# A change to a kernel

A Trainium2 kernel in Tile for eight cores. Each change is traced through the code before it is run; then its result is given, and at the end why.

## The inputs

From the reference program:

~~~python
kernel_name = 'mk_sandwich_d1_jaxref_r8_a65bbf'
~~~

The reference program's inputs, by name, type and shape, before any split over the cores:

~~~text
L0_attn_x: bfloat16 [4, 512, 256]
L0_attn_Wq: bfloat16 [256, 256]
L0_attn_Wk: bfloat16 [256, 256]
L0_attn_Wv: bfloat16 [256, 256]
L0_attn_Wo: bfloat16 [256, 256]
L0_ffn_gate_w: bfloat16 [16, 256]
L0_ffn_expert_gate_up: bfloat16 [16, 352, 256]
L0_ffn_expert_down: bfloat16 [16, 256, 176]
L0_ffn_shared_gate_up: bfloat16 [1408, 256]
L0_ffn_shared_down: bfloat16 [256, 704]
L0_ffn_shared_gate_vec: bfloat16 [1, 256]
~~~

## The kernel

This version passes the check below. Parts that the changes do not touch are left out, as marked.

~~~python
import numpy as np
from concourse import mybir
import concourse.bass as bass
F16 = mybir.dt.float16
BF = mybir.dt.bfloat16
F32 = mybir.dt.float32
I32 = mybir.dt.int32
ACT = mybir.ActivationFunctionType
ALU = mybir.AluOpType
EPS = 1e-5
G8 = [list(range(8))]
NT = 28
def input_shard_spec():
    return {
        "L0_attn_x": (("core_a", "core_b"), None, None),
        "L0_ffn_expert_gate_up": (("core_a", "core_b", "hbm"), None, None),
        "L0_ffn_expert_down": (("core_a", "core_b", "hbm"), None, None),
    }
def _constants():
    ident = np.eye(128, dtype=np.float32)
    perm = np.zeros((128, 256), np.float32)
    for hd in range(8):
        for d in range(16):
            perm[16 * hd + d, 32 * hd + d] = 1.0
            if d % 2 == 0:
                perm[16 * hd + d + 1, 32 * hd + 16 + d] = -1.0
            else:
                perm[16 * hd + d - 1, 32 * hd + 16 + d] = 1.0
    r = np.arange(128)
# ... lines 30 to 41 left out
    for p in range(128):
        d = p % 32
        tab[p] = cos[:, d // 2] if d < 16 else sin[:, (d - 16) // 2]
    by_half = []
    for h in range(2):
# ... lines 47 to 50 left out
class _Plan:
    LAT = 0.17
    FREES = 30.0
    DUR_FREE = {"big": 3, "one": 1, "two": 1}
    def __init__(self):
        self.ops = []
    def add(self, eng, dur, fn, deps=(), alloc=None, free=None, at=0.0, bias=0.0):
        op = {"e": eng, "d": dur, "fn": fn, "deps": [d for d in deps if d is not None], "alloc": alloc, "free": free, "at": at, "b": bias, "i": len(self.ops)}
        self.ops.append(op)
        return op
    def order(self):
        ops = self.ops
        users = [[] for _ in ops]
        for o in ops:
            for d in o["deps"]:
                users[d["i"]].append(o)
        for o in reversed(ops):
            o["rank"] = o["d"] + o["b"] + max([u["rank"] + self.LAT for u in users[o["i"]]], default=0.0)
        busy = {}
        freed = {k: [0.0] * n for k, n in self.DUR_FREE.items()}
        taken = {k: 0 for k in self.DUR_FREE}
        left = list(ops)
        done = []
        while left:
            best = {}
            for o in left:
                if any("t1" not in d for d in o["deps"]):
                    continue
                t = max([o["at"], busy.get(o["e"], 0.0)] + [d["t1"] + (self.LAT if d["e"] != "P" or o["e"] != "P" else 0.0) for d in o["deps"]])
                k = o["alloc"]
                if k:
                    if taken[k] >= len(freed[k]):
                        continue
                    t = max(t, freed[k][taken[k]] + self.LAT)
                best.setdefault(o["e"], []).append((t, o))
            assert best, "no step can start"
            pick = None
            for e, c in best.items():
                t0 = min(t for t, _ in c)
                t, o = max(((t, o) for t, o in c if t <= t0 + 0.05), key=lambda x: (x[1]["rank"] + (self.FREES if x[1]["free"] else 0.0), -x[1]["i"]))
                if pick is None or t < pick[0]:
                    pick = (t, o)
            t, o = pick
            o["t0"], o["t1"] = t, t + o["d"]
            busy[o["e"]] = o["t1"]
            if o["alloc"]:
                taken[o["alloc"]] += 1
            if o["free"]:
                freed[o["free"]].append(o["t1"])
            left.remove(o)
            done.append(o)
        done.sort(key=lambda o: o["t0"])
        return done
def kernel(tc, ins, outs):
    nc = tc.nc
    ET = mybir.EngineType
    with tc.manual_schedule(engines={ET.PE, ET.Activation, ET.DVE}):
        _body(tc, nc, ins, outs)
SUM_LO, SUM_HI = 1e-25, 1e30
NEG = -3.0e38
def _body(tc, nc, ins, outs):
    ET = mybir.EngineType
    c1_np, c2_np, tab_np, hq_np = _constants()
    c1_d = nc.inline_tensor(c1_np, name="c1")
    c2_d = nc.inline_tensor(c2_np, name="c2")
    tab_d = nc.inline_tensor(tab_np, name="rope")
    hq_d = nc.inline_tensor(hq_np, name="rope_half")
    x_d = ins["L0_attn_x"]
    out_d = outs[0]
    with tc.sbuf_pool(name="sb", bufs=1) as sb, tc.sbuf_pool(name="wk", bufs=3) as wk, \
            tc.psum_pool(name="ps", bufs=1) as ps:
        def big(name):
            return ps.tile([128, 2, 512], F32, name=name, tag="big", bufs=3)
        def one(name, tag="one"):
            return ps.tile([128, 512], F32, name=name, tag=tag, bufs=1)
        nc.scalar.preload_act_table_set("natural_log_exp_and_others")
        xt = [sb.tile([128, 2, 256], BF, name="xt%d" % t) for t in range(2)]
        c1 = sb.tile([128, 384], F16, name="c1")
        c2 = sb.tile([128, 216], F16, name="c2")
        tab = sb.tile([128, 512], F16, name="tab")
        wn = {nm: sb.tile([128, 2, 256], BF, name="w" + nm) for nm in ("k", "q", "v", "o")}
        def load_x(t):
            nc.sync.dma_start(out=xt[t][:], in_=x_d[0, 256 * t:256 * t + 256, :].rearrange("(j p) d -> p j d", p=128))
        def load_w(nm, eng):
            eng.dma_start(out=wn[nm][:], in_=ins["L0_attn_W" + nm].rearrange("(b p) i -> p b i", p=128))
# ... lines 136 to 142 left out
        warm = sb.tile([128, 512], BF, name="warm")
        nc.vector.memset(warm[:], 0.0)
        pid = nc.sync.partition_id()
        h = nc.sync.snap(pid % 2)
        hq = sb.tile([128, 320], F16, name="hq")
        nc.sync.dma_start(out=hq[:], in_=hq_d[bass.ds(h, 1)].rearrange("o p c -> (o p) c"))
        dve_h = nc.vector.snap(nc.vector.partition_id() % 2)
        cnt = sb.tile([128, 2], F32, name="cnt")
        onec = sb.tile([128, 1], F32, name="onec")
        flag = sb.tile([1, 1], I32, name="flag")
        an = [sb.tile([128, 16, 32], F16, name="an%d" % t) for t in range(2)]
        aT = [sb.tile([128, 4, 128], F16, name="aT%d" % t) for t in range(2)]
        wop = sb.tile([128, 2, 16, 32], BF, name="wop")
# ... lines 156 to 159 left out
        VA = [sb.tile([128, 2, 16, 32], F16, name="VA%d" % t) for t in range(2)]
        eps = sb.tile([128, 1], F32, name="eps")
        nc.gpsimd.memset(eps[:], EPS)
        nc.gpsimd.dma_start(out=c2[:], in_=c2_d[:, :])
        for t in range(2):
            nc.vector.memset(VA[t][:, :, :, 16:32], 0.0)
            nc.vector.memset(VA[t][:, :, :, 16:17], 1.0)
        gnat = sb.tile([88, 8, 256], BF, name="gnat")
        snat = sb.tile([88, 2, 256], BF, name="snat")
        dnat = sb.tile([128, 2, 2, 176], BF, name="dnat")
        sdnat = sb.tile([128, 2, 96], BF, name="sdnat")
        xq = sb.tile([128, 2, 256], BF, name="xq")
        gw = sb.tile([17, 256], BF, name="gw")
# ... lines 173 to 182 left out
        GS = sb.tile([128, 16, 4, 6], BF, name="GS")
        GA = [sb.tile([128, 16, 4, 11], BF, name="GA%d" % i) for i in range(2)]
        D = [sb.tile([128, 256], BF, name="D%d" % i) for i in range(4)]
        nc.gpsimd.memset(GS[:, 8:16, :, 5], 0.0)
        dre = sb.tile([128, 2, 22, 2, 8], BF, name="dre")
# ... lines 188 to 192 left out
        T = {}
        pl = _Plan()
        add = pl.add
        GB = 25.0
        NSTIR = 0
        U = 1.0 / 2.0
        def pe(cols):
            return cols * U / 1000.0
        def wtile(shape, dt, name, bufs=3):
            return wk.tile(shape, dt, name=name, tag=name, bufs=bufs)
        kept = {}
        def ptile(shape, dt, name):
            if name not in kept:
                kept[name] = sb.tile(shape, dt, name=name)
            return kept[name]
        def rsqrt(var, key, dep):
            def s0():
                T[key, "v"] = ptile([128, 1], F32, "v_" + key)
                nc.vector.tensor_scalar(out=T[key, "v"][:], in0=var(), scalar1=EPS, scalar2=256.0, op0=ALU.add, op1=ALU.mult)
            def s1():
                T[key, 0] = ptile([128, 1], F32, "y0_" + key)
                nc.vector.tensor_scalar(out=T[key, 0][:].bitcast(I32), in0=T[key, "v"][:].bitcast(I32), scalar1=-0.5, scalar2=1597463007.0, op0=ALU.mult, op1=ALU.add)
            def sa(k):
                def f():
                    T[key, "a"] = ptile([128, 1], F32, "a%d_%s" % (k, key))
                    nc.vector.scalar_tensor_tensor(out=T[key, "a"][:], in0=T[key, k][:], scalar=T[key, "v"][:, 0:1], in1=T[key, k][:], op0=ALU.mult, op1=ALU.mult)
                return f
            def sy(k, c):
                def f():
                    T[key, k + 1] = ptile([128, 1], F32, "y%d_%s" % (k + 1, key))
                    nc.vector.scalar_tensor_tensor(out=T[key, k + 1][:], in0=T[key, "a"][:], scalar=c, in1=T[key, k][:], op0=ALU.subtract, op1=ALU.mult)
                return f
            o = add("V", 0.07, s0, [dep])
            o = add("V", 0.07, s1, [o])
            for k, c in ((0, 3.0), (1, 12.0)):
                o = add("V", 0.13, sa(k), [o])
                o = add("V", 0.07, sy(k, c), [o])
            return o
        def ln(src, key, deps):
            def s0():
                T[key, "bs"] = ptile([128, 6], F32, "bs_" + key)
                nc.vector.bn_stats(out=T[key, "bs"][:], in_=src())
            def s1():
                T[key, "mv"] = ptile([128, 2], F32, "mv_" + key)
                nc.vector.bn_aggr(out=T[key, "mv"][:], in_=T[key, "bs"][:])
            o = add("V", 0.335, s0, deps)
            o = add("V", 0.075, s1, [o])
            return rsqrt(lambda: T[key, "mv"][:, 1:2], key, o)
        xn = [sb.tile([128, 2, 256], F16, name="xn%d" % t) for t in range(2)]
        xnT = [sb.tile([128, 2, 256], F16, name="xnT%d" % t) for t in range(2)]
        wT = {nm: [sb.tile([128, 512], BF, name="wT%s%d" % (nm, i)) for i in range(2)] for nm in ("k", "q")}
        wvT = sb.tile([128, 2, 256], BF, name="wvT")
        KT = [[sb.tile([128, 2, 256], F16, name="KT%d%d" % (t, g)) for g in range(2)] for t in range(2)]
        QT = [sb.tile([128, 4, 128], F16, name="QT%d" % t) for t in range(2)]
        mv1 = [sb.tile([128, 2, 2], F32, name="mv1_%d" % t) for t in range(2)]
        QA = [sb.tile([128, 4, 128], F16, name="QA%d" % t) for t in range(2)]
        o_xnT = []
        for t in range(2):
            def stat(j, t=t):
                def f():
                    T["bsx", t, j] = wtile([128, 6], F32, "bs_x", 4)
                    nc.vector.bn_stats(out=T["bsx", t, j][:], in_=xt[t][:, j, :])
                return f
            def aggr(j, t=t):
                return lambda: nc.vector.bn_aggr(out=mv1[t][:, j, :], in_=T["bsx", t, j][:])
            def rs(t=t):
                lv = wtile([128, 2], F32, "lv", 2)
                nc.scalar.activation(out=lv[:], in_=mv1[t][:, :, 1], func=ACT.Ln, bias=eps[:, 0:1])
                T["rs", t] = wtile([128, 2], F32, "rsx", 2)
                nc.scalar.activation(out=T["rs", t][:], in_=lv[:], func=ACT.Exp, scale=-0.5)
            def app(j, t=t):
                return lambda: nc.vector.tensor_scalar(out=xn[t][:, j, :], in0=xt[t][:, j, :], scalar1=mv1[t][:, j, 0:1], scalar2=T["rs", t][:, j:j + 1],
                                                       op0=ALU.subtract, op1=ALU.mult)
            def xtr(t=t):
                T["xp", t] = big("xp")[:, 0, :].bitcast(F16)[:, 0:512].rearrange("p (a b) -> p a b", a=2)
                for jj in range(2):
                    for hh in range(2):
                        nc.tensor.transpose(T["xp", t][:, hh, 128 * jj:128 * jj + 128], xn[t][:, jj, 128 * hh:128 * hh + 128], ident)
            at = (2.4, 3.25)[t]
            st = [add("V", 0.335, stat(j), at=at) for j in range(2)]
            ag = [add("V", 0.075, aggr(j), [st[j]], bias=3.0) for j in range(2)]
            r = add("A", 0.45, rs, ag)
            ap = [add("V", 0.256, app(j), [r]) for j in range(2)]
            xp = add("P", pe(512), xtr, ap, alloc="big")
            o_xnT.append(add("V", 0.331, lambda t=t: nc.vector.tensor_copy(xnT[t][:], T["xp", t]), [xp], free="big"))
        o_wT = {}
        for nm in ("q", "k"):
            def mm(nm=nm):
                T["wp", nm] = big("wp")
                for ih in range(2):
                    for b in range(2):
                        nc.tensor.matmul(T["wp", nm][:, ih, 256 * b:256 * b + 256], lhsT=wn[nm][:, b, 128 * ih:128 * ih + 128], rhs=perm, start=True, stop=True)
            def cp(ih, nm=nm):
                return lambda: nc.scalar.copy(wT[nm][ih][:], T["wp", nm][:, ih, :])
            o = add("P", pe(1024), mm, at=(3.6 if nm == "q" else 4.0), alloc="big")
            c0 = add("A", 0.478, cp(0), [o])
            c1_ = add("A", 0.478, cp(1), [o, c0], free="big")
            o_wT[nm] = [c0, c1_]
        def wvm():
            T["wvp"] = one("wvp", "two")
            wvv = T["wvp"][:].bitcast(F16)
            for b in range(2):
                for ih in range(2):
                    nc.tensor.transpose(wvv[:, 256 * ih + 128 * b:256 * ih + 128 * b + 128], wn["v"][:, b, 128 * ih:128 * ih + 128].bitcast(F16), ident)
        o = add("P", pe(512), wvm, at=6.7, alloc="two", bias=30.0)
        o_wv = add("A", 0.478, lambda: nc.scalar.copy(wvT[:], T["wvp"][:].bitcast(BF)[:, 0:512].rearrange("p (a b) -> p a b", a=2)), [o], free="two")
        o_QT, o_KT, o_VA = [], [[], []], []
        def proj(nm, t):
            def half(hf_):
                def f():
                    if hf_ == 0:
                        T["pr", nm, t] = big(nm + "p")
                    for g in (2 * hf_, 2 * hf_ + 1):
                        for ih in range(2):
                            nc.tensor.matmul(T["pr", nm, t][:, g // 2, 256 * (g % 2):256 * (g % 2) + 256], lhsT=wT[nm][ih][:, 128 * g:128 * g + 128],
                                             rhs=xnT[t][:, ih, :], start=(ih == 0), stop=(ih == 1))
                return f
            a = add("P", pe(1024), half(0), o_wT[nm] + [o_xnT[t]], alloc="big")
            return add("P", pe(1024), half(1), [a])
        for t in range(2):
            def qmul(t=t):
                src = T["pr", "q", t][:].rearrange("p b (a c g) -> p g (b a) c", a=2, g=2)[:, bass.ds(dve_h, 1)].rearrange("p o a c -> p (o a) c")
                nc.vector.tensor_tensor(out=QA[t][:], in0=src, in1=hq[:, 128 * t:128 * t + 128].unsqueeze(1).to_broadcast([128, 4, 128]), op=ALU.mult)
            def qfold(t=t):
                T["qs", t] = one("qs")
                nc.tensor.matmul(T["qs", t][:], lhsT=fold, rhs=QA[t][:].rearrange("p a b -> p (a b)"), start=True, stop=True)
            def kmul(g, t=t):
                return lambda: nc.vector.tensor_tensor(out=KT[t][g][:], in0=T["pr", "k", t][:, g, :].rearrange("p (a c) -> p a c", a=2),
                                                       in1=tab[:, 256 * t:256 * t + 256].unsqueeze(1).to_broadcast([128, 2, 256]), op=ALU.mult)
            def vmm(t=t):
                T["vp", t] = one("vp")
                for j in range(2):
                    for ih in range(2):
                        nc.tensor.matmul(T["vp", t][:, 256 * j:256 * j + 256], lhsT=xnT[t][:, ih, 128 * j:128 * j + 128], rhs=wvT[:, ih, :], start=(ih == 0), stop=(ih == 1))
# ... lines 327 to 335 left out
        def shp():
            T["sp"] = one("sp_", "two")
            sv = T["sp"][:].bitcast(F16).rearrange("p (a b) -> p a b", a=2)
            for hh in range(2):
                for gu in range(2):
                    nc.tensor.transpose(sv[:, 0, 256 * hh + 88 * gu:256 * hh + 88 * gu + 88], snat[:, gu, 128 * hh:128 * hh + 128].bitcast(F16), ident[0:88, 0:88])
                nc.tensor.transpose(sv[0:96, 1, 128 * hh:128 * hh + 128], sdnat[:, hh, :].bitcast(F16), ident)
        def shc(hh):
            def f():
                ssrc = T["sp"][:].bitcast(BF).rearrange("p (a b) -> p a b", a=2)[:, 0, 256 * hh:256 * hh + 176].rearrange("p (g q) -> p g q", g=2)
                nc.vector.tensor_copy(GS[:, :, 2 * hh:2 * hh + 2, 0:5], ssrc[:, :, 0:80].rearrange("p g (m q) -> p q g m", m=5))
                nc.vector.tensor_copy(GS[:, 0:8, 2 * hh:2 * hh + 2, 5], ssrc[:, :, 80:88].rearrange("p g q -> p q g"))
            return f
        def shd():
            nc.vector.tensor_copy(D[3][0:96, :], T["sp"][:].bitcast(BF).rearrange("p (a b) -> p a b", a=2)[0:96, 1, 0:256])
# ... lines 351 to 354 left out
        def gph(hh):
            def f():
                T["gp", hh] = one("gp", "two")
                gv = T["gp", hh][:].bitcast(F16)
                for j in range(8):
                    nc.tensor.transpose(gv[:, 88 * j:88 * j + 88], gnat[:, j, 128 * hh:128 * hh + 128].bitcast(F16), p88)
            return f
        def gcp(grp, hh):
            def f():
                src = T["gp", hh][:].bitcast(BF)[:, 0:704].rearrange("p (j r e c) -> p r e j c", j=8, r=2, e=2)
                dst = GA[grp][:, :, 2 * hh:2 * hh + 2, :].rearrange("p (e j) g t -> p e j (g t)", e=2)
                nc.vector.tensor_copy(dst, src[:, grp])
            return f
# ... lines 368 to 373 left out
        def dcopy():
            for hh in range(2):
                nc.gpsimd.tensor_copy(dre[:, hh], dnat[:, hh].rearrange("p e (t j) -> p t e j", j=8))
        def dtr():
            T["dp"] = one("dp", "two")[:]
            dv = T["dp"].bitcast(F16)
            for gr in range(3):
                n = (128, 128, 96)[gr]
                for hh in range(2):
                    src = dre[:, hh].rearrange("p t e j -> p (t e j)")[:, 128 * gr:128 * gr + n].bitcast(F16)
                    nc.tensor.transpose(dv[0:n, 256 * gr + 128 * hh:256 * gr + 128 * hh + 128], src, ident)
            for hh in range(2):
                nc.tensor.transpose(dv[:, 768 + 32 * hh:768 + 32 * hh + 17], gw[:, 128 * hh:128 * hh + 128].bitcast(F16), ident[0:17, 0:17])
        def dcp(gr):
            n = (128, 128, 96)[gr]
            return lambda: nc.vector.tensor_copy(D[gr][0:n, :], T["dp"].bitcast(BF)[0:n, 256 * gr:256 * gr + 256])
        gwT = sb.tile([128, 2, 17], BF, name="gwT")
        o = add("G", 0.85, dcopy, at=6.4)
        o = add("P", pe(768), dtr, [o], alloc="two", bias=GB)
        def gwc():
            nc.vector.tensor_copy(gwT[:], T["dp"].bitcast(BF)[:, 768:832].rearrange("p (a b) -> p a b", a=2)[:, :, 0:17])
# ... lines 395 to 399 left out
        GSall = sb.tile([128, 8 * 16, 4, 6], BF, name="GSall")
        GAall = [sb.tile([128, 8 * 16, 4, 11], BF, name="GAall%d" % i) for i in range(2)]
        DS = sb.tile([128, 6, 256], BF, name="DS")
        DA = sb.tile([128, 8, 256], BF, name="DA")
        DB = sb.tile([128, 8, 256], BF, name="DB")
        DC = sb.tile([128, 6, 256], BF, name="DC")
        def send_weights():
            gpat = "R p c -> S p R c"
            dpat = "R (t p) f -> S (R p) t f"
            def gop(dst, src):
                return (dst[:].rearrange("p (r q) a t -> p r (q a t)", r=8), src[:].rearrange("p q a t -> p (q a t)"), gpat, dst)
            sends = [gop(GSall, GS), (DS[:], D[3][0:96, :], dpat, DS), gop(GAall[0], GA[0]), (DA[:], D[0][:], dpat, DA),
                     gop(GAall[1], GA[1]), (DB[:], D[1][:], dpat, DB), (DC[:], D[2][0:96, :], dpat, DC)]
            with tc.collective(replica_groups=G8, shared_outs=[s_[3][:] for s_ in sends], sems=7) as cc:
                incs = [cc.remote_dma_broadcast_einops(d, s_, remote_sem=cc.sems[i], repeat=pat, sizes={"p": 16} if pat is dpat else None) for i, (d, s_, pat, _) in enumerate(sends)]
                for i, s_ in enumerate(sends):
                    cc.wait_inc(cc.sems[i], incs[i], acquire=[s_[3][:]])
        nop = lambda: None
        x_GS = add("X", 2.1, nop, [o_GS])
# ... lines 419 to 425 left out
        def w_gu(t, k, hh):
            if t >= 22:
                return GSall[:, :, 2 * hh + k, t - 22]
            return GAall[t // 11][:, :, 2 * hh + k, t % 11]
        def w_d(t):
            if t >= 22:
                return DS[:, t - 22, :]
            return (DA, DB, DC)[t // 8][:, t % 8, :]
        def x_up(t):
            return x_GS if t >= 22 else (x_G0, x_G1)[t // 11]
        def x_down(t):
            return x_DS if t >= 22 else (x_DA, x_DB, x_DC)[t // 8]
        WoT = sb.tile([128, 4, 256], BF, name="WoT")
        def wpad():
            nc.gpsimd.tensor_copy(wop[:, :, :, 0:16], wn["o"][:].rearrange("p b (h d) -> p b h d", d=16))
        def wom():
            T["op"] = one("op_", "two")
            ov = T["op"][:].bitcast(F16)
            for b in range(2):
                for g in range(4):
                    nc.tensor.transpose(ov[:, 256 * g + 128 * b:256 * g + 128 * b + 128], wop[:, b, 4 * g:4 * g + 4, :].rearrange("p h d -> p (h d)").bitcast(F16), ident)
        def woc():
            nc.vector.tensor_copy(WoT[:].rearrange("p a b -> p (a b)"), T["op"][:].bitcast(BF))
        o = add("G", 0.85, wpad, at=7.3)
        o = add("P", 0.5, wom, [o], alloc="two", bias=10.0)
        o_wo = add("V", 0.66, woc, [o], free="two")
        NB = {0: (128, 64), 1: (128, 128, 128, 64)}
        W = {0: 192, 1: 448}
        def att_pair(t, i):
            g, pr = i // 2, i % 2
            def f():
                sx = T["sx", t, i] = big("sx")
                for kb in range(len(NB[t])):
                    n = NB[t][kb]
                    for j in range(2):
                        rows = slice(64 * pr + 32 * j, 64 * pr + 32 * j + 32)
                        nc.tensor.matmul(sx[:, j, 128 * kb:128 * kb + n], lhsT=KT[kb // 2][g // 2][rows, g % 2, 128 * (kb % 2):128 * (kb % 2) + 128], rhs=QT[t][rows, g, 128 - n:128],
                                         start=True, stop=True, tile_position=(64 * pr + 32 * j, 0))
            return f
        def att_exp(t, i):
            def f():
                px = T["px", t, i] = wtile([128, 2, W[t]], BF, "px%d" % t, 8)
                nc.scalar.activation(out=px[:], in_=T["sx", t, i][:, :, 0:W[t]], func=ACT.Exp)
            return f
        def att_mask(t, i):
            def f():
                px = T["px", t, i]
                vx = px[:, :, W[t] - 192:W[t]].rearrange("p i (a c) -> p i a c", c=64)[:, :, 0:3:2, :]
                nc.vector.tensor_tensor(out=vx, in0=vx, in1=mask.unsqueeze(1).unsqueeze(1).to_broadcast([128, 2, 2, 64]), op=ALU.mult)
            return f
        def att_pv(t, g):
            def f():
                if g == 0:
                    T["po", t] = one("po%d" % t)
                po = T["po", t]
                nb = len(NB[t])
                for kb in range(nb):
                    n = NB[t][kb]
                    for j in range(4):
                        hd = 4 * g + j
                        nc.tensor.matmul(po[32 * j:32 * j + 32, 128 * g + 128 - n:128 * g + 128], lhsT=VA[kb // 2][:, kb % 2, hd, :], rhs=T["px", t, hd // 2][:, j % 2, 128 * kb:128 * kb + n],
                                         start=(kb == 0), stop=(kb == nb - 1), skip_group_check=True, tile_position=(0, 32 * j))
            return f
        x1 = [sb.tile([128, 256], F32, name="x1_%d" % t) for t in range(2)]
        x1c = [sb.tile([128, 256], F32, name="x1c_%d" % t) for t in range(2)]
        xn2T = [sb.tile([128, 2, 128], F16, name="xn2T%d" % t) for t in range(2)]
        cwsg = [sb.tile([128, 2, 128], BF, name="cwsg%d" % t) for t in range(2)]
        o_x2, o_cw, o_x1c, o_po, o_exp, o_ok, o_res = [], [], [], [], [], [], {}
        def attention(t, prev):
            pvs = None
            for g in range(4):
                ms = []
                for i in (2 * g, 2 * g + 1):
                    deps = [o_QT[t], o_KT[0][g // 2]] + ([o_KT[1][g // 2]] if t else []) + [prev]
                    prev = add("P", (0.15, 0.35)[t], att_pair(t, i), deps, alloc="big", bias=(4.0, 0.0)[t])
                    e = add("A", (0.371, 0.798)[t], att_exp(t, i), [prev], free="big")
                    o_exp.append(e)
                    ms.append(add("V", 0.2, att_mask(t, i), [e]))
                pvs = add("P", (0.25, 0.5)[t], att_pv(t, g), ms + [o_VA[0]] + ([o_VA[1]] if t else []) + ([pvs] if pvs else []), alloc=(None if pvs else "one"))
            o_po.append(pvs)
            return prev
        def mid(t):
            key = "m%d" % t
            def n_1():
                T[key, "pT"] = wtile([128, 16, 32], F32, "pT", 2)
                nc.vector.transpose(out=T[key, "pT"][:].rearrange("p a b -> p (a b)"), in_=T["po", t][:])
            def n0():
                T[key, "rc"] = wtile([128, 16], F32, "rc", 2)
                nc.vector.reciprocal(out=T[key, "rc"][:], in_=T[key, "pT"][:, :, 16])
            def n1():
                nc.vector.tensor_tensor(out=an[t][:, :, 0:16], in0=T[key, "pT"][:, :, 0:16], in1=T[key, "rc"][:].unsqueeze(2).to_broadcast([128, 16, 16]), op=ALU.mult)
            def n4():
                nc.vector.transpose(out=aT[t][:].rearrange("p a b -> p (a b)"), in_=an[t][:].rearrange("p a b -> p (a b)"))
            def n2():
                T[key, "cl"] = wtile([128, 16], F32, "cl", 2)
                nc.vector.tensor_scalar(out=T[key, "cl"][:], in0=T[key, "pT"][:, :, 16], scalar1=SUM_LO, scalar2=SUM_HI, op0=ALU.max, op1=ALU.min)
            def n3():
                T[key, "eq"] = wtile([128, 16], F32, "eq", 2)
                nc.vector.scalar_tensor_tensor(out=T[key, "eq"][:], in0=T[key, "cl"][:], scalar=1.0, in1=T[key, "pT"][:, :, 16], op0=ALU.mult, op1=ALU.is_equal, accum_out=cnt[:, t:t + 1])
            o = ot = add("V", 0.66, n_1, [o_po[t]], free="one")
            o = add("V", 0.17, n0, [o])
            o = add("V", 0.335, n1, [o])
            o = add("V", 0.6, n4, [o])
            n = add("V", 0.1, n2, [ot])
            o_ok.append(add("V", 0.1, n3, [n]))
            return o
        def wo_ln(t, o):
            key = "m%d" % t
            first = len(pl.ops)
            def tr(src, name):
                def f():
                    T[key, name] = one("tp", "two")[:].bitcast(F16)
                    for kk in range(2):
                        nc.tensor.transpose(T[key, name][:, 128 * kk:128 * kk + 128], T[key, src][:, 128 * kk:128 * kk + 128], ident)
                return f
            def wo():
                T[key, "wo"] = one("wo", "two")
                for kk in range(4):
                    nc.tensor.matmul(T[key, "wo"][:, 0:256], lhsT=aT[t][:, kk, :], rhs=WoT[:, kk, :], start=(kk == 0), stop=(kk == 3))
            o = add("P", 0.85, wo, o + [o_wo], alloc="two", bias=(0.0, 12.0)[t])
            o = ln(lambda: T[key, "wo"][:, 0:256], "a" + key, [o])
            def res():
                nc.vector.scalar_tensor_tensor(out=x1[t][:], in0=T[key, "wo"][:, 0:256], scalar=T["a" + key, 2][:, 0:1], in1=xq[:, t, :], op0=ALU.mult, op1=ALU.add)
            o_res[t] = o = add("V", 0.396, res, [o], free="two")
            o = ln(lambda: x1[t][:], "b" + key, [o])
            def nrm():
                T[key, "xn2"] = ptile([128, 256], F16, "xn2_" + key)
                nc.vector.tensor_scalar(out=T[key, "xn2"][:], in0=x1[t][:], scalar1=T["b" + key, "mv"][:, 0:1], scalar2=T["b" + key, 2][:, 0:1], op0=ALU.subtract, op1=ALU.mult)
            o = add("V", 0.32, nrm, [o])
            o = add("P", pe(256), tr("xn2", "tp2"), [o], alloc="two")
            o = add("V", 0.2, lambda: nc.vector.tensor_copy(xn2T[t][:], T[key, "tp2"][:, 0:256].rearrange("p (a b) -> p a b", a=2)), [o], free="two")
            o_x2.append(o)
            def c0():
                T[key, "mr"] = ptile([128, 1], F32, "mr_" + key)
                nc.vector.tensor_tensor(out=T[key, "mr"][:], in0=T["a" + key, "mv"][:, 0:1], in1=T["a" + key, 2][:], op=ALU.mult)
            def c1f():
                nc.vector.tensor_scalar(out=x1c[t][:], in0=x1[t][:], scalar1=T[key, "mr"][:, 0:1], scalar2=None, op0=ALU.subtract)
            o = add("V", 0.07, c0, [o_res[t]])
            o_x1c.append(add("V", 0.263, c1f, [o]))
            return pl.ops[first:]
        def router(t, o):
            key = "m%d" % t
            def r0():
                T[key, "lg"] = one("lg", "two")
                for kk in range(2):
                    nc.tensor.matmul(T[key, "lg"][:, 0:17], lhsT=xn2T[t][:, kk, :], rhs=gwT[:, kk, :], start=(kk == 0), stop=(kk == 1))
            def r1():
                T[key, "l"] = wtile([128, 17], F32, "l", 2)
                nc.vector.tensor_copy(T[key, "l"][:], T[key, "lg"][:, 0:17])
            def r2():
                T[key, "m8"] = wtile([128, 8], F32, "m8", 2)
                nc.vector.max(out=T[key, "m8"][:], in_=T[key, "l"][:, 0:16])
            def r3():
                ls = T[key, "ls"] = wtile([128, 17], F32, "ls", 2)
                nc.vector.tensor_scalar(out=ls[:, 16:17], in0=T[key, "l"][:, 16:17], scalar1=-1.0, scalar2=None, op0=ALU.mult)
                nc.vector.tensor_scalar(out=ls[:, 0:16], in0=T[key, "l"][:, 0:16], scalar1=T[key, "m8"][:, 0:1], scalar2=None, op0=ALU.subtract)
            def r4():
                T[key, "e"] = wtile([128, 17], F32, "e", 2)
                nc.scalar.activation(out=T[key, "e"][:], in_=T[key, "ls"][:], func=ACT.Tanh, scale=0.5)
            def r5():
                m4 = T[key, "m4"] = wtile([128, 8], F32, "m4", 2)
                nc.vector.tensor_copy(m4[:, 0:4], T[key, "m8"][:, 0:4])
                nc.vector.memset(m4[:, 4:8], 3.0e38)
            def r6():
                T[key, "rl"] = wtile([128, 16], F32, "rl", 2)
                nc.vector.match_replace(out=T[key, "rl"][:], in_to_replace=T[key, "m4"][:], in_values=T[key, "l"][:, 0:16], imm_value=-3.0e38)
            def r7():
                T[key, "sel"] = wtile([128, 16], F32, "sel", 2)
                nc.vector.tensor_tensor(out=T[key, "sel"][:], in0=T[key, "rl"][:], in1=T[key, "l"][:, 0:16], op=ALU.not_equal)
            def r8():
                dn = T[key, "dn"] = wtile([128, 16], F32, "dn", 2)
                sg = T[key, "sg"] = wtile([128, 1], F32, "sg", 2)
                nc.vector.tensor_scalar(out=dn[:], in0=T[key, "e"][:, 0:16], scalar1=-1.0, scalar2=1.0, op0=ALU.mult, op1=ALU.add)
                nc.vector.tensor_scalar(out=sg[:], in0=T[key, "e"][:, 16:17], scalar1=-0.5, scalar2=0.5, op0=ALU.mult, op1=ALU.add)
            def r9():
                T[key, "rd"] = wtile([128, 16], F32, "rd", 2)
                nc.vector.reciprocal(out=T[key, "rd"][:], in_=T[key, "dn"][:])
            def r10():
                T[key, "ex"] = wtile([128, 16], F32, "ex", 2)
                nc.vector.scalar_tensor_tensor(out=T[key, "ex"][:], in0=T[key, "e"][:, 0:16], scalar=1.0, in1=T[key, "rd"][:], op0=ALU.add, op1=ALU.mult)
            def r11():
                T[key, "sgx"] = wtile([128, 128], F16, "sgx", 2)
                nc.vector.tensor_copy(T[key, "sgx"][:], T[key, "sg"][:].to_broadcast([128, 128]))
            def r12():
                T[key, "w"] = wtile([128, 16], F32, "w", 2)
                T[key, "sm"] = wtile([128, 1], F32, "sm", 2)
                nc.vector.scalar_tensor_tensor(out=T[key, "w"][:], in0=T[key, "sel"][:], scalar=1.0, in1=T[key, "ex"][:], op0=ALU.mult, op1=ALU.mult, accum_out=T[key, "sm"][:])
            def r13():
                T[key, "rr"] = wtile([128, 1], F32, "rr", 2)
                nc.vector.reciprocal(out=T[key, "rr"][:], in_=T[key, "sm"][:])
            def r14():
                T[key, "cwx"] = wtile([128, 128], F16, "cwx", 2)
                nc.vector.tensor_scalar(out=T[key, "cwx"][:].rearrange("p (e j) -> p e j", j=8), in0=T[key, "w"][:].unsqueeze(2).to_broadcast([128, 16, 8]),
                                        scalar1=T[key, "rr"][:, 0:1], scalar2=None, op0=ALU.mult)
            def r15():
                T[key, "cp"] = one("cp", "two")[:].bitcast(F16)
                nc.tensor.transpose(T[key, "cp"][:, 128:256], T[key, "sgx"][:], ident)
                nc.tensor.transpose(T[key, "cp"][:, 0:128], T[key, "cwx"][:], ident)
            o = add("P", 0.1, r0, o + [o_gw], alloc="two")
            o1 = add("V", 0.08, r1, [o], free="two")
            o2 = add("V", 0.085, r2, [o1])
            o = add("V", 0.2, r3, [o2])
            o4 = add("A", 0.108, r4, [o, o_exp[-1]])
            o5 = add("V", 0.14, r5, [o2])
            o5 = add("V", 0.085, r6, [o5])
            o5 = add("V", 0.085, r7, [o5])
            o8 = add("V", 0.145, r8, [o4])
            o = add("V", 0.17, r9, [o8])
            o = add("V", 0.085, r10, [o])
            o11 = add("V", 0.135, r11, [o8])
            o = add("V", 0.085, r12, [o, o5])
            o = add("V", 0.075, r13, [o])
            o = add("V", 0.196, r14, [o])
            o = add("P", 0.13, r15, [o, o11], alloc="two")
            o_cw.append(add("V", 0.2, lambda: nc.vector.tensor_copy(cwsg[t][:], T[key, "cp"][:, 0:256].rearrange("p (a b) -> p a b", a=2)), [o], free="two"))
        prev = attention(0, None)
        attention(1, prev)
        o_silu = add("A", 1.283, lambda: nc.scalar.preload_act_table_set("silu_and_others"), [o_exp[-1]], bias=30.0)
        n_0 = mid(0)
        n_1 = mid(1)
        steps = wo_ln(0, [n_0])
        def stir():
            w_ = big("stir")
            for b in range(2):
                nc.tensor.matmul(w_[:, b, :], lhsT=warm[:, 0:128], rhs=warm[:], start=True, stop=True)
        o = o_po[1]
        for _ in range(NSTIR):
            o = add("P", 0.5, stir, [o], alloc="big", free="big")
        def ck0():
            T["ck"] = one("ck", "two")
            for t in range(2):
                nc.tensor.matmul(T["ck"][0:1, 0:1], lhsT=cnt[:, t:t + 1], rhs=onec[:], start=(t == 0), stop=(t == 1))
        def ck1():
            nc.vector.tensor_scalar(out=flag[:], in0=T["ck"][0:1, 0:1], scalar1=-4096.0, scalar2=None, op0=ALU.add)
        o = add("P", 0.1, ck0, o_ok, alloc="two")
        o = add("V", 0.07, ck1, [o], free="two")
        def careful():
            nc.scalar.preload_act_table_set("natural_log_exp_and_others")
            M = sb.tile([128, 256], F32, name="M")
            mt = one("mt", "two")[:].bitcast(F16)
            nc.vector.memset(M[0:64, 128:256], NEG)
            nc.vector.memset(M[64:128, 0:128], 0.0)
            nc.tensor.transpose(mt[0:64, 0:128], mask, ident)
            nc.tensor.transpose(mt[64:128, 128:256], mask, ident, tile_position=(0, 64))
            for b in range(2):
                r, c = slice(64 * b, 64 * b + 64), slice(128 * b, 128 * b + 128)
                nc.vector.tensor_scalar(out=M[r, c], in0=mt[r, c], scalar1=-NEG, scalar2=NEG, op0=ALU.mult, op1=ALU.add)
            su = sb.tile([128, 2, 16], F32, name="su")
            mx = sb.tile([128, 2, 16], F32, name="mx")
            for t in range(2):
                nk = 256 * t + 256
                P = sb.tile([128, 16, nk], F16, name="P%d" % t, tag="P")
                for hd in range(16):
                    g, rows = hd // 4, slice(32 * (hd % 4), 32 * (hd % 4) + 32)
                    sc = one("sc")
                    for k in range(t + 1):
                        nc.tensor.matmul(sc[:, 256 * k:256 * k + 256], lhsT=QT[t][rows, g, :], rhs=KT[k][g // 2][rows, g % 2, :], start=True, stop=True, tile_position=(rows.start, 0))
                    sm = wtile([128, 512], F32, "c_s", 1)
                    if t:
                        nc.vector.tensor_copy(sm[:, 0:256], sc[:, 0:256])
                    nc.vector.tensor_tensor(out=sm[:, nk - 256:nk], in0=sc[:, nk - 256:nk], in1=M[:], op=ALU.add)
                    nc.vector.tensor_reduce(out=mx[:, t, hd:hd + 1], in_=sm[:, 0:nk], axis=mybir.AxisListType.X, op=ALU.max, negate=True)
                    nc.scalar.activation(out=P[:, hd, :], in_=sm[:, 0:nk], func=ACT.Exp, bias=mx[:, t, hd:hd + 1], accum_out=su[:, t, hd:hd + 1])
                nc.vector.reciprocal(out=su[:, t], in_=su[:, t])
                with tc.For_i(0, 16, iteration_sync="reg_based") as hd:
                    p1 = wtile([128, 512], F16, "c_p", 1)
                    nc.vector.tensor_copy(p1[:, 0:nk], P[:, bass.ds(hd, 1), :].rearrange("p o k -> p (o k)"))
                    v1 = wtile([128, 4, 16], F16, "c_v", 2)
                    for k in range(t + 1):
                        nc.vector.tensor_copy(v1[:, 2 * k:2 * k + 2, :], VA[k][:, :, bass.ds(hd, 1), 0:16].rearrange("p b o d -> p b (o d)"))
                    pt = one("pt", "two")[:].bitcast(F16)
                    for b in range(nk // 128):
                        nc.tensor.transpose(pt[:, 128 * b:128 * b + 128], p1[:, 128 * b:128 * b + 128], ident)
                    pT = wtile([128, 512], F16, "c_t", 1)
                    nc.vector.tensor_copy(pT[:, 0:nk], pt[:, 0:nk])
                    ov = one("ov", "two")
                    for b in range(nk // 128):
                        nc.tensor.matmul(ov[:, 0:16], lhsT=pT[:, 128 * b:128 * b + 128], rhs=v1[:, b, :], start=(b == 0), stop=(b == nk // 128 - 1))
                    s1 = wtile([128, 1], F32, "c_s1", 2)
                    nc.vector.tensor_copy(s1[:], su[:, t, bass.ds(hd, 1)])
                    dst = an[t][:, bass.ds(hd, 1), 0:16].rearrange("p o d -> p (o d)")
                    nc.vector.tensor_scalar(out=dst, in0=ov[:, 0:16], scalar1=s1[:, 0:1], scalar2=None, op0=ALU.mult)
            for t in range(2):
                at = one("c_at", "two")[:].bitcast(F16)
                for g in range(4):
                    nc.tensor.transpose(at[:, 128 * g:128 * g + 128], an[t][:, 4 * g:4 * g + 4, :].rearrange("p h d -> p (h d)"), ident)
                nc.vector.tensor_copy(aT[t][:].rearrange("p a b -> p (a b)"), at[:, 0:512])
            for s_ in steps:
                if s_.get("out"):
                    s_["fn"]()
            nc.scalar.preload_act_table_set("silu_and_others")
        def branch():
            v = nc.values_load(flag[0:1, 0:1], engines=mybir.ALL_ENGINES, skip_runtime_bounds_check_because="only compared with zero")
            with tc.If(v != 0, preferred_fallthrough_block=False):
                was = dict(T)
                careful()
                T.clear()
                T.update(was)
        o_if = add("B", 0.4, branch, [o, n_1, o_silu, o_res[0]])
        router(0, [o_if, o_x2[0]])
        steps1 = wo_ln(1, [n_1, o_if])
        router(1, [o_x2[1]])
        quads = [(22, 23, 24, 25), (26, 27, 0, 1)] + [tuple(range(2 + 4 * i, 6 + 4 * i)) for i in range(5)]
        def up(k):
            t, q = k // 7, quads[k % 7]
            def f():
                gu = T["gu", k] = big("gu")
                for b in range(2):
                    for ti, tile in enumerate(q):
                        for hh in range(2):
                            nc.tensor.matmul(gu[:, b, 128 * ti:128 * ti + 128], lhsT=w_gu(tile, b, hh), rhs=xn2T[t][:, hh, :], start=(hh == 0), stop=(hh == 1))
            return f
        def silu(k):
            def f():
                T["hs", k] = wtile([128, 512], BF, "hs", 12)
                nc.scalar.activation(out=T["hs", k][:], in_=T["gu", k][:, 0, :], func=ACT.Silu)
            return f
        def mul(k):
            def f():
                T["ht", k] = wtile([128, 4, 128], BF, "ht", 12)
                nc.vector.tensor_tensor(out=T["ht", k][:].rearrange("p a b -> p (a b)"), in0=T["gu", k][:, 1, :], in1=T["hs", k][:], op=ALU.mult)
            return f
        def scale(k, eng):
            t, qi = k // 7, k % 7
            def f():
                h2 = T["h2", k] = wtile([128, 4, 128], BF, "h2", 12)
                for (a, b, which) in (((0, 4, 1),), ((0, 2, 1), (2, 4, 0)))[qi] if qi < 2 else ((0, 4, 0),):
                    eng.tensor_tensor(out=h2[:, a:b, :], in0=T["ht", k][:, a:b, :], in1=cwsg[t][:, which, :].unsqueeze(1).to_broadcast([128, b - a, 128]), op=ALU.mult)
            return f
        def down(k):
            t, qi = k // 7, k % 7
            def f():
                if qi == 0:
                    T["y", t] = one("y%d" % t, ("one", "two")[t])
                for ti, tile in enumerate(quads[qi]):
                    nc.tensor.matmul(T["y", t][:, 0:256], lhsT=T["h2", k][:, ti, :], rhs=w_d(tile), start=(qi == 0 and ti == 0), stop=(qi == 6 and ti == 3))
            return f
        o_y = []
        pu = pd = None
        for k in range(14):
            t, q = k // 7, quads[k % 7]
            pu = add("P", pe(2048), up(k), [pu, o_send, o_if, o_x2[t]] + [x_up(i) for i in q], alloc="big")
            s_ = add("A", 0.478, silu(k), [pu, o_exp[-1]])
            m_ = add("V", 0.602, mul(k), [s_], free="big")
            if k >= 5 and k % 2 == 0:
                c_ = add("G", 1.15, scale(k, nc.gpsimd), [m_, o_cw[t], x_DC])
            else:
                c_ = add("V", 0.37, scale(k, nc.vector), [m_, o_cw[t]])
            pd = add("P", pe(1024), down(k), [pd, c_, o_send] + [x_down(i) for i in q], alloc=(("one", "two")[t] if k % 7 == 0 else None))
            if k % 7 == 6:
                o_y.append(pd)
        every = [sb.tile([128, 8, 256], BF, name="every%d" % t) for t in range(2)]
        def fin_norm(t, rs):
            def f():
                T["t0", t] = wtile([128, 256], F32, "t0", 2)
                nc.vector.tensor_scalar(out=T["t0", t][:], in0=T["y", t][:, 0:256], scalar1=T["f%d" % t, "mv"][:, 0:1], scalar2=rs()[:, 0:1], op0=ALU.subtract, op1=ALU.mult)
            return f
        def fin_out(t):
            def f():
                ob = wtile([128, 256], BF, "ob", 2)
                nc.vector.tensor_tensor(out=ob[:], in0=T["t0", t][:], in1=x1c[t][:], op=ALU.add)
                with tc.collective(replica_groups=G8, shared_outs=[every[t][:]], sems=1) as cc:
                    inc = cc.remote_dma_broadcast_einops(every[t][:], ob[:], remote_sem=cc.sems[0], repeat="R p f -> S p R f")
                    cc.wait_inc(cc.sems[0], inc, acquire=[every[t][:]])
                nc.sync.dma_start(out=out_d[:, :, :].rearrange("b (t p h) d -> t p b (h d)", t=2, h=2)[t],
                                  in_=every[t][:].rearrange("p (b h) d -> p b (h d)", h=2))
            return f
        o = ln(lambda: T["y", 0][:, 0:256], "f0", [o_y[0]])
        o = add("V", 0.33, fin_norm(0, lambda: T["f0", 2]), [o], free="one")
        add("V", 0.26, fin_out(0), [o, o_x1c[0]])
        o_ld = add("A", 1.283, lambda: nc.scalar.preload_act_table_set("natural_log_exp_and_others"), [s_])
        def fs0():
            T["f1", "bs"] = wtile([128, 6], F32, "bs_f1")
            nc.vector.bn_stats(out=T["f1", "bs"][:], in_=T["y", 1][:, 0:256])
        def fs1():
            T["f1", "mv"] = wtile([128, 2], F32, "mv_f1")
            nc.vector.bn_aggr(out=T["f1", "mv"][:], in_=T["f1", "bs"][:])
        def frs():
            lv = wtile([128, 1], F32, "lvf")
            nc.scalar.activation(out=lv[:], in_=T["f1", "mv"][:, 1:2], func=ACT.Ln, bias=eps[:, 0:1])
            T["f1", "rs"] = wtile([128, 1], F32, "rsf")
            nc.scalar.activation(out=T["f1", "rs"][:], in_=lv[:], func=ACT.Exp, scale=-0.5)
        o = add("V", 0.335, fs0, [o_y[1]])
        o = add("V", 0.075, fs1, [o])
        o = add("A", 0.45, frs, [o, o_ld])
        o = add("V", 0.33, fin_norm(1, lambda: T["f1", "rs"]), [o], free="two")
        add("V", 0.26, fin_out(1), [o, o_x1c[1]])
        wps = big("wps")
        for i in range(7):
            nc.tensor.matmul(wps[:, 0, :], lhsT=warm[:, 0:128], rhs=warm[:], start=True, stop=True)
        for o in pl.order():
            o["fn"]()
            o["out"] = True
~~~

## The check

Each version is built for the chip and then run in the instruction-level simulator with its race detector on. The run must end, and the outputs must be finite and agree with the reference within bounds. A version can fail by a data race, a semaphore race, a deadlock, NaN or inf, wrong values, a read of memory that it has not written, or a refusal by the build. The simulator fills memory that was never written with NaN and refuses most reads of bytes that still belong to an earlier tile. Tile gives a tile its slot at its first write; tiles of one tag take their slots in the order in which the code first writes them, while other ready work may be reordered; a deadlock over slots is found when the kernel is built.

## Change 1, to the kernel above

~~~diff
--- before.py
+++ after.py
@@ -76,6 +76,8 @@
             for o in left:
                 if any("t1" not in d for d in o["deps"]):
                     continue
+                if o["e"] == "B" and any(len(freed[k]) - n != taken[k] for k, n in self.DUR_FREE.items()):
+                    continue
                 t = max([o["at"], busy.get(o["e"], 0.0)] + [d["t1"] + (self.LAT if d["e"] != "P" or o["e"] != "P" else 0.0) for d in o["deps"]])
                 k = o["alloc"]
                 if k:
@@ -99,7 +101,6 @@
                 freed[o["free"]].append(o["t1"])
             left.remove(o)
             done.append(o)
-        done.sort(key=lambda o: o["t0"])
         return done
 def kernel(tc, ins, outs):
     nc = tc.nc
@@ -228,7 +229,14 @@
                 o = add("V", 0.13, sa(k), [o])
                 o = add("V", 0.07, sy(k, c), [o])
             return o
-        def ln(src, key, deps):
+        def rsqrt_act(var, key, dep):
+            def s0():
+                lv = ptile([128, 1], F32, "lv_" + key)
+                nc.scalar.activation(out=lv[:], in_=var(), func=ACT.Ln, bias=eps[:, 0:1])
+                T[key, 2] = ptile([128, 1], F32, "rs_" + key)
+                nc.scalar.activation(out=T[key, 2][:], in_=lv[:], func=ACT.Exp, scale=-0.5)
+            return add("A", 0.42, s0, [dep])
+        def ln(src, key, deps, act=False):
             def s0():
                 T[key, "bs"] = ptile([128, 6], F32, "bs_" + key)
                 nc.vector.bn_stats(out=T[key, "bs"][:], in_=src())
@@ -237,7 +245,7 @@
                 nc.vector.bn_aggr(out=T[key, "mv"][:], in_=T[key, "bs"][:])
             o = add("V", 0.335, s0, deps)
             o = add("V", 0.075, s1, [o])
-            return rsqrt(lambda: T[key, "mv"][:, 1:2], key, o)
+            return (rsqrt_act if act else rsqrt)(lambda: T[key, "mv"][:, 1:2], key, o)
         xn = [sb.tile([128, 2, 256], F16, name="xn%d" % t) for t in range(2)]
         xnT = [sb.tile([128, 2, 256], F16, name="xnT%d" % t) for t in range(2)]
         wT = {nm: [sb.tile([128, 512], BF, name="wT%s%d" % (nm, i)) for i in range(2)] for nm in ("k", "q")}
@@ -490,7 +498,7 @@
         x1c = [sb.tile([128, 256], F32, name="x1c_%d" % t) for t in range(2)]
         xn2T = [sb.tile([128, 2, 128], F16, name="xn2T%d" % t) for t in range(2)]
         cwsg = [sb.tile([128, 2, 128], BF, name="cwsg%d" % t) for t in range(2)]
-        o_x2, o_cw, o_x1c, o_po, o_exp, o_ok, o_res = [], [], [], [], [], [], {}
+        o_x2, o_cw, o_x1c, o_po, o_exp, o_ok, o_res, o_rs2 = [], [], [], [], [], [], {}, {}
         def attention(t, prev):
             pvs = None
             for g in range(4):
@@ -539,15 +547,16 @@
                         nc.tensor.transpose(T[key, name][:, 128 * kk:128 * kk + 128], T[key, src][:, 128 * kk:128 * kk + 128], ident)
                 return f
             def wo():
-                T[key, "wo"] = one("wo", "two")
+                T[key, "wo"] = one("wo", ("two", "one")[t])
                 for kk in range(4):
                     nc.tensor.matmul(T[key, "wo"][:, 0:256], lhsT=aT[t][:, kk, :], rhs=WoT[:, kk, :], start=(kk == 0), stop=(kk == 3))
-            o = add("P", 0.85, wo, o + [o_wo], alloc="two", bias=(0.0, 12.0)[t])
-            o = ln(lambda: T[key, "wo"][:, 0:256], "a" + key, [o])
+            o = add("P", 0.85, wo, o + [o_wo], alloc=("two", "one")[t], bias=(0.0, 12.0)[t])
+            o = ln(lambda: T[key, "wo"][:, 0:256], "a" + key, [o], t == 0)
             def res():
                 nc.vector.scalar_tensor_tensor(out=x1[t][:], in0=T[key, "wo"][:, 0:256], scalar=T["a" + key, 2][:, 0:1], in1=xq[:, t, :], op0=ALU.mult, op1=ALU.add)
-            o_res[t] = o = add("V", 0.396, res, [o], free="two")
-            o = ln(lambda: x1[t][:], "b" + key, [o])
+            o_res[t] = o = add("V", 0.396, res, [o], free=("two", "one")[t])
+            o = ln(lambda: x1[t][:], "b" + key, [o], t == 0)
+            o_rs2[t] = o
             def nrm():
                 T[key, "xn2"] = ptile([128, 256], F16, "xn2_" + key)
                 nc.vector.tensor_scalar(out=T[key, "xn2"][:], in0=x1[t][:], scalar1=T["b" + key, "mv"][:, 0:1], scalar2=T["b" + key, 2][:, 0:1], op0=ALU.subtract, op1=ALU.mult)
@@ -625,7 +634,7 @@
             o1 = add("V", 0.08, r1, [o], free="two")
             o2 = add("V", 0.085, r2, [o1])
             o = add("V", 0.2, r3, [o2])
-            o4 = add("A", 0.108, r4, [o, o_exp[-1]])
+            o4 = add("A", 0.108, r4, [o, o_silu])
             o5 = add("V", 0.14, r5, [o2])
             o5 = add("V", 0.085, r6, [o5])
             o5 = add("V", 0.085, r7, [o5])
@@ -640,17 +649,16 @@
             o_cw.append(add("V", 0.2, lambda: nc.vector.tensor_copy(cwsg[t][:], T[key, "cp"][:, 0:256].rearrange("p (a b) -> p a b", a=2)), [o], free="two"))
         prev = attention(0, None)
         attention(1, prev)
-        o_silu = add("A", 1.283, lambda: nc.scalar.preload_act_table_set("silu_and_others"), [o_exp[-1]], bias=30.0)
         n_0 = mid(0)
         n_1 = mid(1)
         steps = wo_ln(0, [n_0])
+        o_silu = add("A", 1.283, lambda: nc.scalar.preload_act_table_set("silu_and_others"), [o_exp[-1], o_rs2[0]], bias=30.0)
         def stir():
             w_ = big("stir")
-            for b in range(2):
-                nc.tensor.matmul(w_[:, b, :], lhsT=warm[:, 0:128], rhs=warm[:], start=True, stop=True)
+            nc.tensor.matmul(w_[:, 0, :], lhsT=warm[:, 0:128], rhs=warm[:], start=True, stop=True)
         o = o_po[1]
         for _ in range(NSTIR):
-            o = add("P", 0.5, stir, [o], alloc="big", free="big")
+            o = add("P", 0.3, stir, [o], alloc="big", free="big")
         def ck0():
             T["ck"] = one("ck", "two")
             for t in range(2):
@@ -713,7 +721,8 @@
             for s_ in steps:
                 if s_.get("out"):
                     s_["fn"]()
-            nc.scalar.preload_act_table_set("silu_and_others")
+            if o_silu.get("out"):
+                nc.scalar.preload_act_table_set("silu_and_others")
         def branch():
             v = nc.values_load(flag[0:1, 0:1], engines=mybir.ALL_ENGINES, skip_runtime_bounds_check_because="only compared with zero")
             with tc.If(v != 0, preferred_fallthrough_block=False):
@@ -721,7 +730,7 @@
                 careful()
                 T.clear()
                 T.update(was)
-        o_if = add("B", 0.4, branch, [o, n_1, o_silu, o_res[0]])
+        o_if = add("B", 0.4, branch, [o, n_1, o_res[0]])
         router(0, [o_if, o_x2[0]])
         steps1 = wo_ln(1, [n_1, o_if])
         router(1, [o_x2[1]])
@@ -765,7 +774,7 @@
         for k in range(14):
             t, q = k // 7, quads[k % 7]
             pu = add("P", pe(2048), up(k), [pu, o_send, o_if, o_x2[t]] + [x_up(i) for i in q], alloc="big")
-            s_ = add("A", 0.478, silu(k), [pu, o_exp[-1]])
+            s_ = add("A", 0.478, silu(k), [pu, o_silu])
             m_ = add("V", 0.602, mul(k), [s_], free="big")
             if k >= 5 and k % 2 == 0:
                 c_ = add("G", 1.15, scale(k, nc.gpsimd), [m_, o_cw[t], x_DC])
~~~

### Trace

1. Hunks in diff order.
 - `order()`: a "B" step is skipped unless `len(freed[k]) - n == taken[k]` for tags big, one and two.
 - `done.sort` is removed, so steps are emitted in pick order.
 - `rsqrt_act` is new: a ScalarE Ln, then Exp, with tiles `lv_<key>` and `rs_<key>`, [128,1] F32. `ln` gains `act`.
 - `o_rs2` is a new dict.
 - `wo_ln`: "wo" of t=1 moves from tag two to tag one; t=0 takes the ScalarE rsqrt in both its layer norms.
 - `r4` depends on `o_silu` instead of `o_exp[-1]`.
 - `o_silu` is created after `steps`, and also depends on `o_rs2[0]`.
 - `stir` is smaller.
 - `careful` ends with a silu preload only if `o_silu` was already emitted.
 - `o_if` loses `o_silu`.
 - `silu(k)` depends on `o_silu`.

2. Emission order. Does pick order emit a reader before its writer? A step is a candidate only when every dependency has "t1", which is set at its pick. So pick order is a topological order of the declared dependencies. For slots, `if taken[k] >= len(freed[k]): continue` lets an allocation be picked only after the freeing step has been picked. For "two", n=1: first trip taken=0, freed=1, allowed; second allocation needs freed=2, so the first tile's last reader has been emitted. With "big", n=3, the fourth allocation needs one free. On each engine `busy` already made pick order equal time order. Program order still has every release ahead of the next first write.

3. Can the guard starve "B" until `assert best` fires? The guard demands allocations equal to frees in all three tags. Steps independent of `o_if` include attention, projections, weight transposes, `ck`, and the t=0 chain of `wo_ln`. Printed pairs: "sx" freed by the exp, "po" by `n_1` (`free="one"`), "ck" by `ck1`, "wo" by `res`, "tp2" by its copy. The holders that live long, y0, y1, "gu", "lg", "cp" and wo of t=1, all come after `o_if` through `router`, `steps1` or `up`. So once the independent steps run out, each tag balances. The frees of qp, kp, qs and vp lie in left-out lines, but one-slot tags must balance there for later users such as y0 to get a slot; for big this is the expected reading only. `wps` is outside the plan and is in neither count.

4. Does the sort's removal matter for the guard? B's `t` comes from its dependencies and can lie before the t0 of steps picked while it was held back. A sort would put B among them, with slots live. Without the sort, B is emitted exactly when all counted slots are free, so "sc" (one), "mt", "pt", "ov" and "c_at" (two) in `careful` find slots whose readers precede the If. That answers the slot-deadlock question for the If.

5. Replay in `careful`: `if s_.get("out"): s_["fn"]()`. Steps are replayed in index order: wo, stats, aggr, rsqrt, res, stats, aggr, rsqrt, nrm, tr, copy, c0, c1f. Could "tp2" be replayed without its copy? The guard means an emitted tr has its copy emitted too, so no. "wo" and `res` are always emitted, since `o_res[0]` is a dependency. Index order satisfies each read: c0 reads `T["am0","mv"]` and `T["am0",2]`, both rewritten earlier. `ptile` returns the tile in `kept`, so the replay rewrites the same bytes that later steps read after `T.update(was)`. If nrm is not yet emitted at B, it runs after the If from those same tiles. What consumes t=0 results and is not in steps? `router(0)` and `up` depend on `o_if`, and x1c is in steps or emitted later. Nothing stale survives.

6. `rsqrt_act` against the old value. Old: v = 256(var+eps). With y the first guess, (y²v−3)·y equals −2y', where y' is the Newton step. Next a = 4y'²v, and (a−12)(−2y') = 8y'(3−y'²v) = 16y''. With y'' = 1/(16·sqrt(var+eps)) that is 1/sqrt(var+eps), positive. New: exp(−0.5·ln(var+eps)), the same number and sign. The key is `T[key, 2]`, which `res`, `nrm` and `c0` read. `eps` is memset before the plan begins. Operands are SBUF [128,1] F32, legal on ScalarE; the Trainium skill's ScalarE page gives bias as a per-partition pointer operand and an error for Exp of up to 165 ULP, which is small beside BF16 outputs.

7. Table sets. Which set is active for the new Ln and Exp? The first preload is `natural_log_exp_and_others`; the Trainium skill's page on ScalarE activation LUTs says that set holds both exp and ln. `o_silu` depends on `o_exp[-1]` and `o_rs2[0]`; the "a" rsqrt precedes the "b" one, so all four activations come ahead of the switch. Tanh (`r4`) and Silu depend on `o_silu`. `careful` has two static cases. If `o_silu` was emitted before B, both paths leave the If with silu. If not, the taken path ends in natural_log_exp, the untaken path is in it too, and `o_silu` follows. The replayed Ln and Exp run under the set loaded at the top of `careful`. `frs` still waits on `o_ld`. Names are bound: `o_silu` is assigned before `router` is called and before `careful` runs.

8. "wo" of t=1 on tag one. Its predecessors in the slot are po1, freed by `n_1`, and the "sc" tiles in the If. Its competitor is y0, allocated by `down(0)`. If wo comes first: `res` of t=1 frees it on a chain that reads xq, writes x1 and needs nothing from y0. If y0 comes first: `down(0..6)`, then `fin_norm(0)` frees it; these need `o_x2[0]` and `o_cw[0]`, and `up(7)`, which needs `o_x2[1]`, follows `up(6)` rather than preceding it. No cycle in either order. y1 on two is allocated by `down(7)`, which needs `o_cw[1]`, by which time tp2, lg and cp of t=1 are freed. The matmul writes 256 F32 columns, 1 KiB inside a 2 KiB bank, with start at kk=0.

9. Rotating SBUF tags of 12 buffers. Does `mul(12)` reuse ht slot 0 before `scale(0)` is emitted? `scale(0)` needs cwsg[0], about 2 µs of router after the If, while `up(7)` must follow all of t=1's wo, layer norms and transpose, and each `up` costs 1.024 in the plan. `mul(12)` therefore comes well after `scale(0)` and `down(0)`. hs slot 0 is read by `mul(0)`, which must free a big slot long before `up(12)`.

10. Remaining edits. NSTIR is 0, so `stir` emits nothing. Two [128,1] tiles replace six per t=0 layer norm, so SBUF use falls. wo(1) still waits on `o_if`, so the aT[1] rewritten in the If is what it reads.

11. Weighing. No fault was found. The riskiest new access is wo of t=1 in the single "one" slot, beside y0 and the If's score tiles; `alloc=("two", "one")[t]` with the matching free in `res`, and the new guard on B, close it. The residue is the left-out frees of the big tag and emission details of the sends. The forecast is a pass.

Verdict before the run: it passes the check (chance of passing: 86 in 100).

### Result

The version passed the check.

## Why change 1 passed

A near version deadlocked:

~~~text
concourse.bass_interp.DeadlockException: Deadlock detected!
Tile mt_738 (needed by I-735, BassTileConditionalBlock from kernel.py::727) is waiting for a slot of tag 'two' of pool 'ps' (bufs=1); all of that tag's slots are held by tp_725.
If the tiles on a line above must be live at the same time, raise bufs= for their tag or give some of them another tag.
Core 0, ins I-1067, InstTensorCopy from kernel.py::564 deadlocked waiting for instruction I-735, BassTileConditionalBlock from kernel.py::727 to start in instruction I-1067
Core 0, ins I-1069, InstMatmult from kernel.py::551 deadlocked waiting for instruction I-1045, InstTensorCopy from kernel.py::719 to complete in instruction I-1069
[cut]
~~~

From that version to this one:

~~~diff
--- before.py
+++ after.py
@@ -77,4 +77,6 @@
                 if any("t1" not in d for d in o["deps"]):
                     continue
+                if o["e"] == "B" and any(len(freed[k]) - n != taken[k] for k, n in self.DUR_FREE.items()):
+                    continue
                 t = max([o["at"], busy.get(o["e"], 0.0)] + [d["t1"] + (self.LAT if d["e"] != "P" or o["e"] != "P" else 0.0) for d in o["deps"]])
                 k = o["alloc"]
@@ -100,5 +102,4 @@
             left.remove(o)
             done.append(o)
-        done.sort(key=lambda o: o["t0"])
         return done
 def kernel(tc, ins, outs):
~~~

The place most open to failure is the conditional block. Inside it `careful` allocates tag "two" for "mt", "pt", "ov" and "c_at", plus "sc" on "one", and both tags have one slot. `If` is scheduled as a unit and `tc.manual_schedule` keeps the written order on PE, Activation and DVE, so here a slot whose last reader on one of these engines is not yet written when the block is emitted can only be released by an instruction that stays behind it.

The message shows that case. `mt_738`, needed by the conditional block, waits for tag 'two', held by `tp_725`. The name "tp" comes from `one("tp", "two")` in `tr`, the t=0 transpose of xn2. Its reader, the copy into `xn2T`, stands behind the block: the message has an `InstTensorCopy` waiting for I-735 to start. Counted from the hunk headers, kernel.py::564 of the near version is the line of that copy and kernel.py::551 is the matmul of `wo`. I-1067 stands before I-1069, the `wo` matmul of t=1, so it is the t=0 copy.

The near version lacked the test on "B" and kept `done.sort(key=lambda o: o["t0"])`. `o_if` depends on `o_res[0]`, not on the transpose or its copy, so the block could fall between them.

Now `len(freed[k]) - n != taken[k]` holds "B" back until every allocation picked so far has its free picked too. Without the sort, pick order is emission order, so an earlier `t0` cannot move the block back between them.

The deciding rule comes from the code and the message: with one slot, and the written order kept by `tc.manual_schedule`, no release placed behind the block that needs it.

On a chip. No chip run of this version is shown, and a pass in the simulator leaves that open.

The trace in hindsight. The forecast was right. Steps 2 to 4 decided it: allocations follow picked frees, the guard balances the tags, and pick order keeps the block there.

Step 3 holds as far as the code is printed. The frees of qp, kp, qs and vp, and those of sp, gp and dp, which it does not name, rest on left-out lines; the pass shows that the tags balanced, since otherwise `assert best` would have fired.

Step 10's count in "Two [128,1] tiles replace six" holds: `rsqrt` makes v, y0, y1 and y2 plus a0 and a1, six.

Step 9 is off in "about 2 µs of router": the plan's durations from `r0` to the copy into `cwsg` sum to about 1.66, and with `LAT` before each of the 13 steps the chain takes about 3.9. 

Step 9's schedule estimate was a guess; the pass settles only that no deadlock arose.

To carry over. When a planner places a conditional that allocates from one-slot tags, check that every earlier allocation's last reader is emitted before it, and that no later sort moves the block.
